# A change to a kernel

A Trainium2 kernel in Tile for eight cores. Each change is traced through the code before it is run; then its result is given, and at the end why.

## The inputs

From the reference program:

~~~python
kernel_name = 'mk_macaron_d1_jaxref_r8_bac1ad'
~~~

The reference program's inputs, by name, type and shape, before any split over the cores:

~~~text
L0_attn_x: bfloat16 [8, 256, 128]
L0_attn_norm_w: bfloat16 [128]
L0_attn_Wq: bfloat16 [128, 128]
L0_attn_bq: bfloat16 [128]
L0_attn_Wk: bfloat16 [128, 128]
L0_attn_bk: bfloat16 [128]
L0_attn_Wv: bfloat16 [128, 128]
L0_attn_bv: bfloat16 [128]
L0_attn_Wo: bfloat16 [128, 128]
L0_attn_bo: bfloat16 [128]
L0_ffn_w_gate: bfloat16 [128, 8]
L0_ffn_b_gate: bfloat16 [8]
L0_ffn_W1: bfloat16 [8, 128, 512]
L0_ffn_b1: bfloat16 [8, 512]
L0_ffn_W2: bfloat16 [8, 512, 128]
L0_ffn_b2: bfloat16 [8, 128]
~~~

## The kernel

This version passes the check below. Parts that the changes do not touch are left out, as marked.

~~~python
# ... lines 1 to 5 stand in the diff
BF16 = mybir.dt.bfloat16
ALU = mybir.AluOpType
ACT = mybir.ActivationFunctionType
# ... lines 9 to 34 stand in the diff
    LAT = {"PE": 0.2, "DVE": 0.15, "ACT": 0.16, "POOL": 0.1, "SP": 0.0}
# ... lines 36 to 46 stand in the diff
        for k in writes:
            if k in self.writer:
                o["deps"].add(self.writer[k])
            for r in self.readers.get(k, ()):
                o["deps"].add(r)
        o["deps"].discard(o["n"])
        for k in reads:
            self.readers.setdefault(k, []).append(o["n"])
        for k in writes:
            self.writer[k] = o["n"]
            self.readers[k] = []
        if bank:
            for k in writes[:slots]:
                self.alloc[k] = bank
# ... lines 61 to 136 stand in the diff
        for start, n, eng, dur in plan:
            if eng == "PE":
                while True:
                    rate = 0.00085 if t < cold else 0.00042
                    cols = min(224, int((start - margin - t - 0.016) / rate) // 16 * 16)
                    if cols < 64:
                        break
                    extra.append((t, None, cols, 0.0))
                    t += cols * rate + 0.016
                t = max(t, start + dur)
        return sorted(plan + extra, key=lambda r: (r[0], -1 if r[1] is None else r[1]))
def kernel(tc, ins, outs):
    nc = tc.nc
    out = outs[0]
    x_in = ins["L0_attn_x"]
    es = ExitStack()
    with es:
# ... lines 154 to 157 left out
        pools = {"A": psA, "B": psB, "C": psC}
        P = Plan({"A": 4, "B": 3})
        T = {}
        def S(name, shape, dt=FP32):
            if name in T:
                return T[name]
            T[name] = const.tile(list(shape), dt, name=name)
            return T[name]
        def psum(pool, name, shape, dt=FP32):
            T[name] = pools[pool].tile(list(shape), dt, name=name, tag=pool)
            return T[name]
        idle = psC.tile([128, 512], FP32, name="idle", tag="idle")
        ENG = {"DVE": nc.vector, "ACT": nc.scalar, "POOL": nc.gpsimd}
        def copy(eng, o, i):
            if eng == "ACT":
                nc.scalar.copy(o, i)
            else:
                ENG[eng].tensor_copy(o, i)
        def pe(dur, reads, writes, fn, bank=None, **kw):
            P.op((("PE", dur),), reads, writes, lambda e: fn(), bank, **kw)
        def dve(dur, reads, writes, fn, **kw):
            P.op((("DVE", dur),), reads, writes, lambda e: fn(), **kw)
        def act(dur, reads, writes, fn, **kw):
# ... lines 181 to 193 stand in the diff
        bgb = S("bgb", [128, E], BF16)
        b2r = S("b2r", [E, 128], BF16)
        wqkvo = S("wqkvo", [128, 4, 128], BF16)
        brow = S("brow", [5, 128], BF16)
        nwb = S("nwb", [128, 128], BF16)
        w1d, w2d = ins["L0_ffn_W1"], ins["L0_ffn_W2"]
        def row(nm):
# ... lines 201 to 258 stand in the diff
            nc.tensor.matmul(psg[:], onesb[:], wg[:], start=True, stop=True)
        pe(0.07, ("onesb", "wg"), ("psg",), sums, bank="B")
        dve(0.07, ("psg",), ("sneg",), lambda: nc.vector.tensor_scalar_mul(sneg[:], T["psg"][:], -1.0))
# ... lines 262 to 269 stand in the diff
            nc.gpsimd.affine_select(out=tri[:], in_=tri[:], compare_op=ALU.is_ge, fill=0.0, base=0,
                                    pattern=[[1, 128]], channel_multiplier=-1)
        pool(0.4, (), ("tri",), mk_tri)
        def cut(eng, p):
            if eng == "POOL":
                nc.gpsimd.affine_select(out=p[:], in_=p[:], compare_op=ALU.is_ge, fill=0.0, base=0,
                                        pattern=[[0, 4], [1, 128]], channel_multiplier=-1)
            else:
                nc.vector.tensor_tensor(p[:], p[:], tri[:].unsqueeze(1).to_broadcast([128, 4, 128]), ALU.mult)
# ... lines 279 to 291 stand in the diff
            dve(0.2, (kx,), ("st" + nm,), lambda: nc.vector.bn_stats(out=st[:], in_=x))
            dve(0.075, ("st" + nm,), ("mv" + nm,), lambda: nc.vector.bn_aggr(out=mv[:], in_=st[:]))
            dve(0.07, ("mv" + nm,), ("ve" + nm,), lambda: nc.vector.tensor_scalar(v[:], mv[:, 1:2], eps, None, ALU.add))
# ... lines 295 to 300 stand in the diff
            def tr():
# ... lines 302 to 309 stand in the diff
                copies(0.158, 0.131, (kx,), ("xh" + nm,), lambda: xh[:], lambda: x)
                P.op((("POOL", 0.41), ("DVE", 0.202)), (kx, "xh" + nm), ("xl" + nm,), lambda g: ENG[g].tensor_tensor(
                    xl[:], x, xh[:], ALU.subtract))
                parts = [(xh[:], "xh" + nm), (xl[:], "xl" + nm)]
            n = len(parts)
            xg = S("xg" + nm, [128, n, 128], BF16)
            def trg():
                pq = psum("B", "pq" + nm, [128, n, 128], BF16)
                for k in range(n):
                    nc.tensor.transpose(pq[:, k, :], parts[k][0], ident[:])
            pe(0.07 * n, tuple(k for _, k in parts) + ("ident",), ("pq" + nm,), trg, bank="B")
            copies(0.158 + 0.09 * (n - 1), 0.131 + 0.07 * (n - 1), ("pq" + nm,), ("xg" + nm,), lambda: xg[:], lambda: T["pq" + nm][:])
            def gate():
                pg = psum("B", "pg" + nm, [128, E])
                for k in range(n):
                    nc.tensor.matmul(pg[:], xg[:, k, :], wg[:], start=(k == 0), stop=(k == n - 1))
            pe(0.06 * n, ("xg" + nm, "wg"), ("pg" + nm,), gate, bank="B")
            lc = S("lc" + nm, [128, E])
            lg, mx, ix = S("lg" + nm, [128, E]), S("mx" + nm, [128, 8]), S("ix" + nm, [128, 8], mybir.dt.uint32)
            nmx, se, ex = S("nmx" + nm, [128, 1]), S("se" + nm, [128, 1]), S("ex" + nm, [128, E])
            ixf, hp, w = S("ixf" + nm, [128, 1]), S("hp" + nm, [128, 1]), S("w" + nm, [128, E])
            wb, wT, bias = S("wb" + nm, [128, E], BF16), S("wT" + nm, [E, 128], BF16), S("bias" + nm, [128, 128])
            dve(0.077, ("pg" + nm, "sneg", "mv" + nm), ("lc" + nm,), lambda: nc.vector.scalar_tensor_tensor(
                lc[:], sneg[:], T["mv" + nm][:, 0:1], T["pg" + nm][:], ALU.mult, ALU.add))
            dve(0.077, ("lc" + nm, "r" + nm, "bgb"), ("lg" + nm,), lambda: nc.vector.scalar_tensor_tensor(
                lg[:], lc[:], T["r" + nm][:], bgb[:], ALU.mult, ALU.add))
            dve(0.077, ("lg" + nm,), ("mx" + nm,), lambda: nc.vector.max(mx[:], lg[:]))
            dve(0.07, ("mx" + nm,), ("nmx" + nm,), lambda: nc.vector.tensor_scalar(
                nmx[:], mx[:, 0:1], -1.0, math.log(2.0), ALU.mult, ALU.add))
            act(0.29, ("lg" + nm, "nmx" + nm), ("ex" + nm, "se" + nm), lambda: nc.scalar.activation(
                ex[:], lg[:], ACT.Exp, bias=nmx[:], accum_out=se[:]))
# ... lines 341 to 343 left out
            dve(0.195, ("ixf" + nm, "hp" + nm, "iota8"), ("w" + nm,), lambda: nc.vector.tensor_scalar(
                w[:], iota8[:], ixf[:], hp[:], ALU.is_equal, ALU.mult))
            pool(0.15, ("w" + nm,), ("wb" + nm,), lambda: nc.gpsimd.tensor_copy(wb[:], w[:]))
            def trw():
                pw = psum("B", "pw" + nm, [E, 128], BF16)
                nc.tensor.transpose(pw[:], wb[:], ident[:])
            pe(0.07, ("wb" + nm, "ident"), ("pw" + nm,), trw, bank="B")
            copies(0.158, 0.131, ("pw" + nm,), ("wT" + nm,), lambda: wT[:], lambda: T["pw" + nm][:])
            def mmb():
                pc = psum("B", "pc" + nm, [128, 128])
                nc.tensor.matmul(pc[:], wT[:], b2r[:], start=True, stop=True)
# ... lines 355 to 379 stand in the diff
                dve(0.263, ("py" + q, "w" + nm, ki), (ko,), lambda o=o, q=q, e=e, i=i: nc.vector.scalar_tensor_tensor(
                    o, T["py" + q][:], w[:, e:e + 1], i, ALU.mult, ALU.add))
# ... lines 382 to 406 stand in the diff
                nc.tensor.transpose(pw[:, j, :], wqkvo[:, j, :], ident[:])
        pe(0.3, ("ident",) + tuple("wqkvo%d" % j for j in range(4)), ("pwT",), trq, bank="A")
        def trb():
            pbr = psum("B", "pbr", [128, 6], BF16)
            nc.tensor.transpose(pbr[:, 0:5], brow[:], ident[0:5, 0:5])
        pe(0.1, ("ident",) + tuple("brow%d" % j for j in range(5)), ("pbr",), trb, bank="B")
        bcol, bcolb = S("bcol", [128, 6]), S("bcolb", [128, 6], BF16)
        dve(0.07, ("pbr",), ("bcol",), lambda: nc.vector.tensor_copy(bcol[:, 0:5], T["pbr"][:, 0:5]))
        dve(0.07, ("pbr",), ("bcolb",), lambda: nc.vector.tensor_copy(bcolb[:, 0:5], T["pbr"][:, 0:5]))
# ... lines 416 to 421 stand in the diff
        copies(0.158, 0.131, ("pwT",), ("WTo",), lambda: WT[:, 3, :], lambda: T["pwT"][:, 3, :])
        bob = S("bob", [128, 128])
        def mmbo():
            pbo = psum("B", "pbo", [128, 128])
            nc.tensor.matmul(pbo[:], bcolb[:, 2:3].to_broadcast([128, 128]), WT[:, 3, :], start=True, stop=False)
            nc.tensor.matmul(pbo[:], bcolb[:, 3:4].to_broadcast([128, 128]), ident[:], start=False, stop=True)
# ... lines 428 to 437 stand in the diff
            def trx(s=s):
                pt = psum("B", "ptm" + s, [128, 128], BF16)
                nc.tensor.transpose(pt[:], T["nm" + s][:], ident[:])
            pe(0.07, ("nm" + s, "ident"), ("ptm" + s,), trx, bank="B")
            xcT = S("xcT" + s, [128, 128], BF16)
            copies(0.158, 0.131, ("ptm" + s,), ("xcT" + s,), lambda xcT=xcT: xcT[:], lambda s=s: T["ptm" + s][:])
            def mmqk(s=s, xcT=xcT):
                pk = psum("B", "pk" + s, [128, 2, 128])
                nc.tensor.matmul(pk[:, 0, :], WT[:, 0, :], xcT[:], start=True, stop=True)
                nc.tensor.matmul(pk[:, 1, :], WT[:, 1, :], xcT[:], start=True, stop=True)
            pe(0.14, ("WT", "xcT" + s), ("pk" + s,), mmqk, bank="B")
            def mmv(s=s, xcT=xcT):
# ... lines 450 to 480 stand in the diff
                nc.vector.tensor_reduce(hm[:], ident[:].rearrange("p (h d) -> p h d", d=8), AX.X, ALU.add)
        dve(0.2, ("ident",), ("hm",), mk_hm)
        nrm, top, thr = S("nrm", [H, 2, 2]), S("top", [H, 2]), S("thr", [H, 1])
        one16, over, fl = S("one16", [H, 1]), S("over", [H, 1]), S("fl", [1, 1])
        pool(0.1, (), ("thr",), lambda: nc.gpsimd.memset(thr[:], LIMIT ** 2))
        pool(0.1, (), ("one16",), lambda: nc.gpsimd.memset(one16[:], 1.0))
# ... lines 487 to 499 stand in the diff
        dve(0.07, ("top", "thr"), ("over",), lambda: nc.vector.scalar_tensor_tensor(
            over[:], top[:, 0:1], top[:, 1:2], thr[:], ALU.mult, ALU.is_gt))
        def mmf():
            pf = psum("B", "pf", [1, 1])
            nc.tensor.matmul(pf[:], over[:], one16[:], start=True, stop=True)
        pe(0.2, ("over", "one16"), ("pf",), mmf, bank="B")
        dve(0.07, ("pf",), ("fl",), lambda: nc.vector.tensor_scalar(fl[:], T["pf"][:], 1.0, None, ALU.min))
        def values(t, i):
            if i == 0:
                psum("B", "po%d" % t, [128, H, 9])
            for j in range(4):
                h = 4 * i + j
                for kt in range(t + 1):
                    nc.tensor.matmul(T["po%d" % t][:, h, :], T["P%d%d%d" % (t, i, kt)][:, j, :], T["va%d" % kt][:, h, :],
                                     start=(kt == 0), stop=(kt == t))
        def post(t):
            s = str(t)
            rec, ob, oT = S("rec" + s, [128, H]), S("ob" + s, [128, H, 8], BF16), S("oT" + s, [128, 128], BF16)
            dve(0.165, ("po" + s,), ("rec" + s,), lambda s=s, rec=rec: nc.vector.reciprocal(rec[:], T["po" + s][:, :, 8]))
            dve(0.202, ("po" + s, "rec" + s), ("ob" + s,), lambda s=s, rec=rec, ob=ob: nc.vector.tensor_tensor(
                ob[:], T["po" + s][:, :, 0:8], rec[:].unsqueeze(2).to_broadcast([128, H, 8]), ALU.mult))
            def tro(s=s, ob=ob):
                pt = psum("B", "pto" + s, [128, 128], BF16)
                nc.tensor.transpose(pt[:], ob[:].rearrange("p h d -> p (h d)"), ident[:])
            pe(0.1, ("ob" + s, "ident"), ("pto" + s,), tro, bank="B")
            copies(0.158, 0.131, ("pto" + s,), ("oT" + s,), lambda oT=oT: oT[:], lambda s=s: T["pto" + s][:])
            def mmo(s=s, oT=oT):
                pp = psum("B", "pp" + s, [128, 128])
                nc.tensor.matmul(pp[:], oT[:], WT[:, 3, :], start=True, stop=True)
            pe(0.07, ("oT" + s, "WTo"), ("pp" + s,), mmo, bank="B")
# ... lines 530 to 536 stand in the diff
                    names = [("%d%d%d" % (t, i, kt), slice(32 * i, 32 * i + 32)) for i in (2 * pair, 2 * pair + 1)]
                    def score(t=t, kt=kt, names=names):
# ... lines 539 to 545 stand in the diff
                        if kt == t:
                            P.op((("POOL", 0.58), ("DVE", 0.335)), ("P" + q, "tri"), ("P" + q,), lambda g, q=q: cut(g, T["P" + q]))
            for i in range(4):
                pe(0.11 * (t + 1), tuple("P%d%d%d" % (t, i, kt) for kt in range(t + 1)) + tuple("va%d" % kt for kt in range(t + 1)),
# ... lines 550 to 558 stand in the diff
                if n is None:
                    nc.tensor.matmul(idle[:, 0:eng], zero[:, 0:128], zero[:, 0:eng], start=True, stop=True)
                else:
                    P.ops[n]["fn"](eng)
        fls, fm, fi = S("fls", [1, 8]), S("fm", [1, 1]), S("fi", [1, 1], mybir.dt.int32)
        with tc.collective(replica_groups=[list(range(8))], shared_outs=[fls[:]], sems=1) as cc:
            (recv,) = cc.sems
            cc.remote_dma_broadcast_einops(fls[:].unsqueeze(2), fl[:], remote_sem=recv, repeat="R p f -> S p R f")
# ... lines 567 to 570 left out
        def gather(t, nm):
            every = S("every" + nm, [128, 8, 128], BF16)
            with tc.collective(replica_groups=[list(range(8))], shared_outs=[every[:]], sems=1) as cc:
                (recv,) = cc.sems
                cc.remote_dma_broadcast_einops(every[:], mine[t][:], remote_sem=recv, repeat="R p f -> S p R f")
# ... lines 576 to 579 left out
        with tc.If(unsafe > 0, preferred_fallthrough_block=False):
            P = Plan({})
            for t in range(2):
                for i in range(4):
                    ss, m = [], []
                    rows = slice(32 * i, 32 * i + 32)
                    for kt in range(t + 1):
                        q = "%d%d%d" % (t, i, kt)
                        sc = psum("A", "r" + q, [128, 4, 128])
                        for j in range(4):
                            nc.tensor.matmul(sc[:, j, :], T["qz%d" % t][rows, j, :], T["kT%d" % kt][rows, :], start=True, stop=True)
                        sd = S("sd%d" % kt, [128, 4, 128])
                        nc.vector.tensor_copy(sd[:], sc[:])
                        if kt == t:
                            nc.gpsimd.affine_select(out=sd[:], in_=sd[:], compare_op=ALU.is_ge, fill=-1e30, base=0,
                                                    pattern=[[0, 4], [-1, 128]], channel_multiplier=1)
                        mk = S("rm" + q, [128, 4])
                        nc.vector.tensor_reduce(mk[:], sd[:], AX.X, ALU.max)
                        ss.append(sd)
                        m.append(mk)
                    if t == 1:
                        nc.vector.tensor_tensor(m[0][:], m[0][:], m[1][:], ALU.max)
                    for kt in range(t + 1):
                        q = "%d%d%d" % (t, i, kt)
                        sd, pq = ss[kt], S("pq%d" % kt, [128, 4, 128], BF16)
                        nc.vector.tensor_tensor(sd[:], sd[:], m[0][:].unsqueeze(2).to_broadcast([128, 4, 128]), ALU.subtract)
                        nc.scalar.activation(pq[:], sd[:], ACT.Exp)
                        pp = psum("A", "rp" + q, [128, 4, 128], BF16)
                        for j in range(4):
                            nc.tensor.transpose(pp[:, j, :], pq[:, j, :], ident[:])
                        nc.vector.tensor_copy(T["P" + q][:], pp[:])
# ... lines 611 to 617 stand in the diff
            gather(1, "1")
~~~

## The check

Each version is built for the chip and then run in the instruction-level simulator with its race detector on. The run must end, and the outputs must be finite and agree with the reference within bounds. A version can fail by a data race, a semaphore race, a deadlock, NaN or inf, wrong values, a read of memory that it has not written, or a refusal by the build. The simulator fills memory that was never written with NaN and refuses most reads of bytes that still belong to an earlier tile. Tile gives a tile its slot at its first write; tiles of one tag take their slots in the order in which the code first writes them, while other ready work may be reordered; a deadlock over slots is found when the kernel is built.

## Change 1, to the kernel above

~~~diff
--- before.py
+++ after.py
@@ -1,5 +1,4 @@
 import math
-import re
 from contextlib import ExitStack
 from concourse import mybir
 FP32 = mybir.dt.float32
@@ -9,26 +8,29 @@
 AX = mybir.AxisListType
 E = 8
 H = 16
-NB = 4
+NB = 0
 COLD = 13.6
 LIMIT = 60.0
 MARGIN = 0.03
-AHEAD = (3.0, 0.0, 4.0, 0.0)
 RMS = (1.0 + 1e-6) ** -0.5
-BOOST = {
-    "P0": -7.0, "P1": -65.9, "W1s2": -0.7, "acc.a1": -18.2, "ixb1": -4.9, "kT0": -4.8, "kT1": -0.9, "lca0": -18.9,
-    "lcb1": -29.4, "mva0": -11.0, "mvb1": -44.5, "mxa1": 26.4, "nwc": -6.3, "pca1": -17.0, "ph.a0": -3.5,
-    "ph.b0": -7.3, "ph.b1": -95.9, "pl1": -3.5, "pl2": -35.0, "po1": -20.6, "pqb1": -4.8, "psg": 14.9,
-    "py.a0": -16.2, "py.a1": -25.0, "py.b0": -31.2, "s1": -12.1, "va1": 1.5, "xa0": -8.3, "xa1": 7.4, "xcT0": 9.5,
-}
-def group(k):
-    m = re.match(r"^(ph|h|py|acc)\d([ab]\d)$", k)
-    if m:
-        return m.group(1) + "." + m.group(2)
-    m = re.match(r"^(s|P)(\d)\d\d$", k)
-    if m:
-        return m.group(1) + m.group(2)
-    return k
+ORDER = """
+0 12 1 67 57 66 69 118 8 62 20 111 2 94 95A 14 4 112 87 6 17 13 113 49 75 88 89 119A 7 72 114 73 90 120 96 51 74 97
+3 121 9 16 115 15 29 122 5 23 91 37 38 123 98 70 116 43 117A 92 21 25 35 124 99 32 93D 100 102 126 71 53 50 77 18
+10 55 19 125 103 128 33 59 101 138 139A 140D 135 137D 136A 270 24 56 68 148 149A 58 60 150A 104 145 146D 147D 155
+105 141 158 143 168 165 127 268 39 31 106 78 107 11 269 156A 157A 159A 129 142 130 30 26 160A 175 54 166A 144 167D
+108A 185 45 131 132D 176A 28 177A 186A 187D 170A 163 161 178 179A 47 151 198 169A 41 44 65 164 180D 199A 162 40 109
+110D 200A 195 197D 188 189A 190A 34 152 196D 48 27 46 181 76 52 183 184 210 212A 42 22 207 209A 182 171 172 201 191
+133 211A 202 217 208A 227A 192 213 222 203 223 153 214 134A 154 230 218 219 173 220 231 224 221 80G 63 232 233 174
+204 205 193 194 215 234 235 206 236A 226 237 216 240A 241A 225 249 239D 243A 250 228 242D 251 83G 238 283 229A 288
+86D 252 271 272 79D 253 273 244A 245G 85D 254 255D 257 286 287G 246D 256 284 289 274 285G 260D 293 259D 262D 36
+258A 261A 247G 264D 291 275 276 290D 292D 248D 265G 294 314 295 315 263D 296 309 297 317 316G 277 298 312 278 318G
+310 299 303 300D 304 305 266G 301 313D 306 307 302 279 311G 319 329 336D 330 331 337D 338 308 320 280 81D 332 339A
+321 322 333 267G 334 82G 340 61 323 335A 341 324 342 343 355 356 325 281 326D 344 282 363 345 346 327 364 328 371
+348 379 359 388 395A 347 357 389 367 84G 349 350 390 380 365 396D 358 391 397 384 366 351 392 352D 360 375 398A 399
+400 393 394D 401 402 361 372 403 376 368 404 405 373 374 353 426 385 354D 406 407 362 414 418 369 419 381 377 422
+408 409 415 370 382 386 434 378 383 410 427 416 430 411A 412 387 417 413D 423 438 420 421 428 424 429 443 435 425
+431 432 64 433 439 436 440 444 437 441 442 445 446
+"""
 def input_shard_spec():
     return {"L0_attn_x": (("core_a", "core_b", "hbm"), None, None)}
 class Plan:
@@ -36,11 +38,9 @@
     def __init__(self, banks):
         self.ops, self.writer, self.readers = [], {}, {}
         self.banks, self.alloc, self.users = banks, {}, {}
-        self.extra = 0.0
-    def op(self, where, reads, writes, fn, bank=None, at=0.0, boost=0.0, slots=1, spare=None):
-        o = dict(where=where, fn=fn, at=at, deps=set(), succ=[], bank=bank, keys=set(reads) | set(writes),
-                 boost=boost + self.extra + BOOST.get(group(writes[0]), 0.0), n=len(self.ops), wr=writes, slots=slots,
-                 spare=self.writer[spare] if spare else None)
+    def op(self, where, reads, writes, fn, bank=None, at=0.0, slots=1):
+        o = dict(where=where, fn=fn, at=at, deps=set(), bank=bank, keys=set(reads) | set(writes),
+                 n=len(self.ops), wr=writes, slots=slots)
         for k in reads:
             if k in self.writer:
                 o["deps"].add(self.writer[k])
@@ -61,76 +61,34 @@
         self.ops.append(o)
         for k in o["keys"]:
             self.users.setdefault(k, []).append(o["n"])
-    def order(self):
-        ops = self.ops
-        for o in ops:
+    def given(self):
+        seq, eng = [], {}
+        for w in ORDER.split() or [str(n) for n in range(len(self.ops))]:
+            n = int(w.rstrip("PDAGS"))
+            seq.append(n)
+            eng[n] = {"P": "PE", "D": "DVE", "A": "ACT", "G": "POOL", "S": "SP"}.get(w[-1], self.ops[n]["where"][0][0])
+        return seq, eng
+    def place(self, seq, eng):
+        ops, free, end, result = self.ops, {e: 0.0 for e in self.LAT}, {}, []
+        last = {b: [None] * n for b, n in self.banks.items()}
+        for n in seq:
+            o, e = ops[n], eng[n]
+            t = max(o["at"], free[e])
             for d in o["deps"]:
-                ops[d]["succ"].append(o["n"])
-        for o in reversed(ops):
-            t = min(w[1] for w in o["where"])
-            lat = self.LAT[o["where"][0][0]]
-            o["path"] = t + max([lat + ops[s]["path"] for s in o["succ"]], default=0.0)
-            o["prio"] = o["path"] + o["boost"]
-        free = {e: 0.0 for e in self.LAT}
-        slots = {b: [0.0] * n for b, n in self.banks.items()}
-        held, left = {}, {k: len(self.users[k]) for k in self.alloc}
-        done, result, wait = {}, [], set(range(len(ops)))
-        ready = [o["n"] for o in ops if not o["deps"]]
-        missing = {o["n"]: len(o["deps"]) for o in ops}
-        while ready:
-            best = None
-            cands = []
-            for n in ready:
-                o = ops[n]
-                t0 = o["at"]
-                if o["bank"]:
-                    if len(slots[o["bank"]]) < o["slots"] + (o["spare"] is not None and o["spare"] not in done):
-                        continue
-                    t0 = max(t0, sorted(slots[o["bank"]])[o["slots"] - 1])
-                for eng, dur in o["where"]:
-                    t = max(t0, free[eng])
-                    for d in o["deps"]:
-                        e2, end = done[d]
-                        t = max(t, end + (self.LAT[e2] if (e2 != eng or eng in ("DVE", "POOL", "ACT")) else 0.0))
-                    cands.append((t, eng, dur, n))
-            assert cands, "no slot"
-            first = {}
-            for t, eng, dur, n in cands:
-                first[eng] = min(first.get(eng, 1e9), t)
-            t_min = min(first.values())
-            pick = [c for c in cands if c[0] <= t_min + 0.03]
-            ends = {}
-            for t, eng, dur, n in cands:
-                if n not in ends or t + dur < ends[n][0]:
-                    ends[n] = (t + dur, eng)
-            good = [c for c in pick if ends[c[3]][1] == c[1]] or None
-            if good is None:
-                pool = [c for c in cands if ends[c[3]][1] == c[1]]
-                tm = min(c[0] for c in pool)
-                good = [c for c in pool if c[0] <= tm + 0.03]
-            t, eng, dur, n = max(good, key=lambda c: (ops[c[3]]["prio"], -c[3]))
-            o = ops[n]
-            if o["bank"]:
-                for k in o["wr"][:o["slots"]]:
-                    slots[o["bank"]].remove(min(slots[o["bank"]]))
-                    held[k] = 0.0
-            free[eng] = t + dur
-            done[n] = (eng, t + dur)
-            result.append((t, n, eng, dur))
-            ready.remove(n)
-            for k in o["keys"]:
-                if k in left:
-                    left[k] -= 1
-                    held[k] = max(held.get(k, 0.0), t + dur + self.LAT[eng])
-                    if left[k] == 0:
-                        slots[self.alloc[k]].append(held[k])
-            for s in o["succ"]:
-                missing[s] -= 1
-                if missing[s] == 0:
-                    ready.append(s)
-        assert len(result) == len(ops), "stuck"
-        self.makespan = max(r[0] + r[3] for r in result)
-        result.sort(key=lambda r: (r[0], r[1]))
+                t = max(t, end[d] + (self.LAT[eng[d]] if eng[d] != e or e in ("DVE", "POOL", "ACT") else 0.0))
+            for k in o["wr"][:o["slots"]] if o["bank"] else ():
+                slot = last[o["bank"]]
+                when = [0.0 if u is None else max((end[m] + (0.0 if eng[m] == "PE" else self.LAT[eng[m]])
+                                                   if m in end else math.inf) for m in self.users[u]) for u in slot]
+                t = max(t, min(when))
+                slot[when.index(min(when))] = k
+            end[n] = t + dict(o["where"])[e]
+            if e != "SP":
+                free[e] = end[n]
+            result.append((t, n, e, dict(o["where"])[e]))
+        assert len(result) == len(ops) and max(end.values()) < math.inf, "stuck"
+        self.makespan = max(end.values())
+        result.sort(key=lambda r: r[0])
         return result
     def with_fill(self, plan, first, cold, margin):
         extra, t = [], first
@@ -181,13 +139,13 @@
             P.op((("ACT", dur),), reads, writes, lambda e: fn(), **kw)
         def pool(dur, reads, writes, fn, **kw):
             P.op((("POOL", dur),), reads, writes, lambda e: fn(), **kw)
-        def at_boost(b):
-            P.extra = b
         def copies(ta, td, reads, writes, o, i, **kw):
             P.op((("DVE", td), ("ACT", ta)), reads, writes, lambda e: copy(e, o(), i()), **kw)
         x0 = S("x0", [128, 2, 128], BF16)
         W1 = S("W1", [128, E, 512], BF16)
-        wl = S("wl", [1, NB, 512], BF16)
+        wl = S("wl", [1, max(NB, 1), 512], BF16)
+        W1s = S("W1s", [128, E, 512], BF16)
+        B8 = S("B8", [E, 512], BF16)
         Wl = S("Wl", [128, max(E - NB, 1), 512], BF16)
         W2 = S("W2", [128, E, 4, 128], BF16)
         wg = S("wg", [128, E], BF16)
@@ -201,58 +159,77 @@
             return ins[nm][:].rearrange("(o e) -> o e", o=1)
         clock = [8.9]
         chan = [9.8]
-        def load(keys, o, i, size, eng="SP"):
+        def load(keys, o, i, size, after=()):
             issue = clock[0]
             clock[0] += 0.38
             chan[0] = max(chan[0], issue + 1.0) + size
-            P.op((("SP", 0.0),), (), tuple("_" + k for k in keys), lambda e: nc.sync.dma_start(out=o, in_=i), at=issue, boost=1000.0 - issue)
+            P.op((("SP", 0.0),), after, tuple("_" + k for k in keys), lambda e: nc.sync.dma_start(out=o, in_=i), at=issue)
             for k in keys:
-                P.op((("SP", 0.0),), ("_" + k,), (k,), lambda e: None, at=chan[0] + 1.0, boost=0.0)
+                P.op((("SP", 0.0),), ("_" + k,), (k,), lambda e: None, at=chan[0] + 1.0)
         def load1(a, b):
-            load(["W1_%d" % e for e in range(a, b)], W1[0:127, a:b, :], w1d[a:b, 0:127, :].rearrange("e d m -> d e m"), 0.395 * (b - a))
+            load(["W1_%d" % e for e in range(a, b)], W1[:, a:b, :], w1d[a:b].rearrange("e d m -> d e m"), 0.395 * (b - a))
         def load2(a, b):
             load(["W2_%d" % e for e in range(a, b)], W2[:, a:b], w2d[a:b].rearrange("e (p t) d -> p e t d", t=4), 0.397 * (b - a))
         load(["x0"], x0[:], x_in[0].rearrange("(t p) d -> p t d", p=128), 0.364)
-        load(["wl"], wl[:], w1d[0:NB, 127, :].unsqueeze(0), 0.02)
-        load1(0, 2)
+        load(["B8"], B8[:], ins["L0_ffn_b1"][:, :], 0.03)
+        load1(0, 1)
         load(["wg"], wg[:], ins["L0_ffn_w_gate"][:, :], 0.06)
-        load(["b1"], W1[127:128, :, :], ins["L0_ffn_b1"][:, :].unsqueeze(0), 0.03)
         load(["bgb"], bgb[:], row("L0_ffn_b_gate").to_broadcast([128, E]), 0.06)
+        load(["b2r"], b2r[:], ins["L0_ffn_b2"][:, :], 0.03)
+        load1(1, 2)
         load2(0, 2)
         load1(2, 4)
         load2(2, 4)
         load1(4, 6)
-        if NB < E:
-            load(["Wl"], Wl[0:127], w1d[NB:E, 127, :].unsqueeze(0).to_broadcast([127, E - NB, 512]), 0.394 * (E - NB))
         load2(4, 6)
         load1(6, 8)
         load2(6, 8)
+        load(["b1"], W1s[127:128, :, :], ins["L0_ffn_b1"][:, :].unsqueeze(0), 0.03)
+        if NB:
+            load(["wl"], wl[:], w1d[0:NB, 127, :].unsqueeze(0), 0.02)
+        def loadl(k):
+            load(["Wl%d" % (k // 4)], Wl[0:127, k - NB:k - NB + 4], w1d[k:k + 4, 127, :].unsqueeze(0).to_broadcast([127, 4, 512]), 0.394 * 4)
+        if NB < 4:
+            loadl(0)
         for j, nm in enumerate(("Wq", "Wk", "Wv", "Wo")):
             load(["wqkvo%d" % j], wqkvo[:, j, :], ins["L0_attn_" + nm][:, :], 0.19)
+        for j, nm in enumerate(("attn_bq", "attn_bk", "attn_bv", "attn_bo", "attn_norm_w")):
+            load(["brow%d" % j], brow[j:j + 1, :], row("L0_" + nm), 0.02)
+        load(["nwb"], nwb[:], row("L0_attn_norm_w").to_broadcast([128, 128]), 0.1)
+        if NB < 8:
+            loadl(4)
         zero = S("zero", [128, 512], BF16)
-        dve(0.3, (), ("zero",), lambda: nc.vector.memset(zero[:], 0.0), boost=99)
+        dve(0.3, (), ("zero",), lambda: nc.vector.memset(zero[:], 0.0))
         mhalf = S("mhalf", [128, 1])
-        dve(0.06, (), ("mhalf",), lambda: nc.vector.memset(mhalf[:], -0.5), boost=98)
+        dve(0.06, (), ("mhalf",), lambda: nc.vector.memset(mhalf[:], -0.5))
         warm = S("warm", [128, 1])
-        act(1.4, ("mhalf",), ("warm",), lambda: nc.scalar.activation(warm[:], mhalf[:], ACT.Exp), boost=99)
+        act(1.4, ("mhalf",), ("warm",), lambda: nc.scalar.activation(warm[:], mhalf[:], ACT.Exp))
         ones = S("ones", [1, 128], BF16)
-        dve(0.15, (), ("ones",), lambda: nc.vector.memset(ones[:], 1.0), boost=97)
-        for k in ("a0", "a1", "b0", "b1"):
+        dve(0.15, (), ("ones",), lambda: nc.vector.memset(ones[:], 1.0))
+        xA = S("xA", [128, 2, 128], BF16)
+        for k in ("b0", "b1"):
             S("xT" + k, [128, 128], BF16)
-            dve(0.15, (), ("xT" + k,), lambda k=k: nc.vector.memset(T["xT" + k][:], 1.0), boost=50)
+            dve(0.15, (), ("xT" + k,), lambda k=k: nc.vector.memset(T["xT" + k][:], 1.0))
         identf = S("identf", [128, 128])
         def mk_identf():
             nc.gpsimd.memset(identf[:], 0.0)
             nc.gpsimd.affine_select(out=identf[:], in_=identf[:], compare_op=ALU.not_equal, fill=1.0, base=0,
                                     pattern=[[-1, 128]], channel_multiplier=1)
-        pool(1.0, (), ("identf",), mk_identf, boost=99)
+        pool(1.0, (), ("identf",), mk_identf)
         iota8 = S("iota8", [128, E])
         pool(0.1, (), ("iota8",), lambda: nc.gpsimd.iota(iota8[:], pattern=[[1, E]], base=0, channel_multiplier=0,
-                                                         allow_small_or_imprecise_dtypes=True), boost=60)
+                                                         allow_small_or_imprecise_dtypes=True))
         ident = S("ident", [128, 128], BF16)
         dve(0.135, ("identf",), ("ident",), lambda: nc.vector.tensor_copy(ident[:], identf[:]))
+        b1c = S("b1c", [128, 4, E])
+        def trb1():
+            pb = psum("B", "pb1", [128, 4, E], BF16)
+            for mt in range(4):
+                nc.tensor.transpose(pb[:, mt, :], B8[:, mt::4], ident[0:E, 0:E])
+        pe(0.3, ("B8", "ident"), ("pb1",), trb1, bank="B")
+        dve(0.1, ("pb1",), ("b1c",), lambda: nc.vector.tensor_copy(b1c[:], T["pb1"][:]))
         onesb = S("onesb", [128, 128], BF16)
-        pool(0.2, (), ("onesb",), lambda: nc.gpsimd.memset(onesb[:], 1.0), boost=55)
+        pool(0.2, (), ("onesb",), lambda: nc.gpsimd.memset(onesb[:], 1.0))
         sneg = S("sneg", [128, E])
         def sums():
             psg = psum("B", "psg", [128, E])
@@ -262,8 +239,6 @@
         jm = S("jm", [128, 4])
         dve(0.2, ("ident",), ("jm",), lambda: nc.vector.tensor_reduce(
             jm[:], ident[:].rearrange("p (i j d) -> p j i d", i=4, j=4), AX.XY, ALU.add))
-        jmb = S("jmb", [128, 4, 128], BF16)
-        pool(0.55, ("jm",), ("jmb",), lambda: nc.gpsimd.tensor_copy(jmb[:], jm[:].unsqueeze(2).to_broadcast([128, 4, 128])))
         tri = S("tri", [128, 128], BF16)
         def mk_tri():
             nc.gpsimd.memset(tri[:], 1.0)
@@ -279,13 +254,6 @@
         for t in range(2):
             S("va%d" % t, [128, H, 9], BF16)
             pool(0.15, (), ("va%d" % t,), lambda t=t: nc.gpsimd.memset(T["va%d" % t][:], 1.0))
-        def gload(key, o, i, at):
-            pool(0.53, (), ("_" + key,), lambda: nc.gpsimd.dma_start(out=o, in_=i), at=at)
-            P.op((("SP", 0.0),), ("_" + key,), (key,), lambda e: None, at=chan[0] + 1.2)
-        gload("b2r", b2r[:], ins["L0_ffn_b2"][:, :], 13.0)
-        for j, nm in enumerate(("attn_bq", "attn_bk", "attn_bv", "attn_bo", "attn_norm_w")):
-            gload("brow%d" % j, brow[j:j + 1, :], row("L0_" + nm), 13.2)
-        gload("nwb", nwb[:], row("L0_attn_norm_w").to_broadcast([128, 128]), 13.4)
         def norm(x, kx, eps, nm, odt, ready=()):
             st, mv, v, r = S("st" + nm, [128, 6]), S("mv" + nm, [128, 2]), S("ve" + nm, [128, 1]), S("r" + nm, [128, 1])
             n = S("n" + nm, [128, 128], odt)
@@ -295,6 +263,23 @@
             pool(0.505, ("ve" + nm, "mhalf"), ("r" + nm,), lambda: nc.gpsimd.tensor_tensor(r[:], v[:], mhalf[:], ALU.pow))
             dve(0.256, (kx, "mv" + nm, "r" + nm), ("n" + nm,), lambda: nc.vector.tensor_scalar(
                 n[:], x, mv[:, 0:1], r[:], ALU.subtract, ALU.mult))
+        def hidden(e):
+            h = S("h%da" % e, [128, 4, 256], BF16)
+            for half in range(2):
+                q = "%d%s" % (e, "xy"[half])
+                def up(q=q, half=half):
+                    ph = psum("A", "ph" + q, [128, 2, 256])
+                    for k in range(2):
+                        nc.tensor.matmul(ph[:, k, :], W1[:, e, 2 * half + k::4], xA[:], start=True, stop=True)
+                pe(0.264, ("W1_%d" % e, "xTa0", "xTa1"), ("ph" + q,), up, bank="A")
+                for k in range(2):
+                    mt = 2 * half + k
+                    def relu(g, q=q, k=k, mt=mt):
+                        if g == "ACT":
+                            nc.scalar.activation(h[:, mt, :], T["ph" + q][:, k, :], ACT.Relu, bias=b1c[:, mt, e:e + 1])
+                        else:
+                            nc.vector.tensor_scalar(h[:, mt, :], T["ph" + q][:, k, :], b1c[:, mt, e:e + 1], 0.0, ALU.add, ALU.max)
+                    P.op((("ACT", 0.295), ("DVE", 0.331)), ("ph" + q, "b1c"), ("h%da%d" % (e, mt),), relu)
         def ffn(x, kx, dst, kd, f, t):
             nm = "%s%d" % (f, t)
             norm(x, kx, 1e-5, nm, BF16)
@@ -302,8 +287,11 @@
                 pt = psum("B", "pt" + nm, [128, 128], BF16)
                 nc.tensor.transpose(pt[:], T["n" + nm][:], ident[:])
             pe(0.07, ("n" + nm, "ident"), ("pt" + nm,), tr, bank="B")
-            xT = T["xT" + nm]
-            copies(0.158, 0.131, ("pt" + nm,), ("xT" + nm,), lambda: xT[0:127, :], lambda: T["pt" + nm][0:127, :])
+            xT = T["xT" + nm] if f == "b" else None
+            if f == "a":
+                copies(0.158, 0.131, ("pt" + nm,), ("xT" + nm,), lambda: xA[:, t, :], lambda: T["pt" + nm][:])
+            else:
+                copies(0.158, 0.131, ("pt" + nm,), ("xT" + nm,), lambda: xT[0:127, :], lambda: T["pt" + nm][0:127, :])
             parts = [(x, kx)]
             if f == "b":
                 xh, xl = S("xh" + nm, [128, 128], BF16), S("xl" + nm, [128, 128], BF16)
@@ -355,25 +343,24 @@
             pe(0.07, ("wT" + nm, "b2r"), ("pc" + nm,), mmb, bank="B")
             copies(0.158, 0.198, ("pc" + nm,), ("bias" + nm,), lambda: bias[:], lambda: T["pc" + nm][:])
             acc = [S("acc%d" % k + nm, [128, 128]) for k in range(2)]
+            yield
             for e in range(E):
                 q = "%d%s" % (e, nm)
-                h = S("h" + q, [128, 4, 128], BF16)
-                def up(e=e, q=q):
-                    ph = psum("A", "ph" + q, [128, 4, 128])
-                    for mt in range(4):
-                        nc.tensor.matmul(ph[:, mt, :], W1[:, e, mt::4], xT[:], start=True, stop=True)
-                def relu(eng, h=h, q=q):
-                    if eng == "ACT":
-                        nc.scalar.activation(h[:], T["ph" + q][:], ACT.Relu)
-                    else:
-                        nc.vector.tensor_scalar(h[:], T["ph" + q][:], 0.0, None, ALU.max)
-                pe(0.27, ("W1s%d" % e, "b1", "xT" + nm), ("ph" + q,), up, bank="A")
-                P.op((("ACT", 0.478),), ("ph" + q,), ("h" + q,), relu)
+                if f == "a":
+                    h, kh = T["h%da" % e][:, :, 128 * t:128 * t + 128], tuple("h%da%d" % (e, mt) for mt in range(4))
+                else:
+                    h, kh = S("h" + q, [128, 4, 128], BF16), ("h" + q,)
+                    def up(e=e, q=q):
+                        ph = psum("A", "ph" + q, [128, 4, 128])
+                        for mt in range(4):
+                            nc.tensor.matmul(ph[:, mt, :], W1s[:, e, mt::4], xT[:], start=True, stop=True)
+                    pe(0.27, ("W1s%d" % e, "b1", "xT" + nm), ("ph" + q,), up, bank="A")
+                    act(0.478, ("ph" + q,), kh, lambda h=h, q=q: nc.scalar.activation(h[:], T["ph" + q][:], ACT.Relu))
                 def down(e=e, q=q, h=h):
                     py = psum("B", "py" + q, [128, 128])
                     for mt in range(4):
                         nc.tensor.matmul(py[:], h[:, mt, :], W2[:, e, mt, :], start=(mt == 0), stop=(mt == 3))
-                pe(0.27, ("h" + q, "W2_%d" % e), ("py" + q,), down, bank="B", spare="w" + nm)
+                pe(0.27, kh + ("W2_%d" % e,), ("py" + q,), down, bank="B")
                 ka = "acc%d" % (e % 2) + nm
                 i, ki = (x, kx) if e == 0 else (bias[:], "bias" + nm) if e == 1 else (acc[e % 2][:], ka)
                 o, ko = (dst, kd) if e == E - 1 else (acc[e % 2][:], ka)
@@ -382,25 +369,29 @@
                 if e == E - 2:
                     dve(0.202, ("acc0" + nm, "acc1" + nm), ("acc1" + nm,), lambda: nc.vector.tensor_tensor(
                         acc[1][:], acc[0][:], acc[1][:], ALU.add))
+                yield
         for e in range(E):
             k = "W1_%d" % e
             if e < NB:
                 def spread(e=e):
                     pl = psum("A", "pl%d" % e, [128, 512])
                     nc.tensor.matmul(pl[:], ones[:], wl[:, e, :], start=True, stop=True)
-                pe(0.43 if e == 0 else 0.22, ("ones", "wl"), ("pl%d" % e,), spread, bank="A", at=0.0 if e == 0 else COLD)
+                pe(0.43, ("ones", "wl"), ("pl%d" % e,), spread, bank="A")
                 dve(0.602, (k, "pl%d" % e), ("W1s%d" % e,), lambda e=e: nc.vector.tensor_tensor(
-                    W1[0:127, e, :], W1[0:127, e, :], T["pl%d" % e][0:127, :], ALU.subtract), at=12.9 if e == 0 else 0.0)
+                    W1s[0:127, e, :], W1[0:127, e, :], T["pl%d" % e][0:127, :], ALU.subtract))
             else:
-                P.op((("DVE", 0.335), ("POOL", 1.45)), (k, "Wl"), ("W1s%d" % e,), lambda g, e=e: ENG[g].tensor_tensor(
-                    W1[0:127, e, :], W1[0:127, e, :], Wl[0:127, e - NB, :], ALU.subtract))
+                P.op((("DVE", 0.335), ("POOL", 1.45)), (k, "Wl%d" % (e // 4)), ("W1s%d" % e,), lambda g, e=e: ENG[g].tensor_tensor(
+                    W1s[0:127, e, :], W1[0:127, e, :], Wl[0:127, e - NB, :], ALU.subtract))
         x1 = [S("x1%d" % t, [128, 128]) for t in range(2)]
         x2 = [S("x2%d" % t, [128, 128]) for t in range(2)]
         mine = [S("mine%d" % t, [128, 128], BF16) for t in range(2)]
-        for t in range(2):
-            at_boost(AHEAD[0] if t == 0 else 0.0)
-            ffn(x0[:, t, :], "x0", x1[t][:], "x1%d" % t, "a", t)
-        at_boost(0.0)
+        rest = [ffn(x0[:, t, :], "x0", x1[t][:], "x1%d" % t, "a", t) for t in range(2)]
+        for r in rest:
+            next(r)
+        for e in range(E):
+            hidden(e)
+            for r in rest:
+                next(r)
         def trq():
             pw = psum("A", "pwT", [128, 4, 128], BF16)
             for j in range(4):
@@ -416,6 +407,9 @@
         nwc, nwr, WT = S("nwc", [128, 1]), S("nwr", [128, 128]), S("WT", [128, 4, 128], BF16)
         dve(0.07, ("bcol",), ("nwc",), lambda: nc.vector.tensor_scalar_mul(nwc[:], bcol[:, 4:5], RMS))
         pool(0.49, ("nwb",), ("nwr",), lambda: nc.gpsimd.tensor_scalar(nwr[:], nwb[:], RMS, None, ALU.mult))
+        bqj, jm8 = S("bqj", [128, 4]), S("jm8", [128, 4])
+        dve(0.07, ("jm",), ("jm8",), lambda: nc.vector.tensor_scalar_mul(jm8[:], jm[:], 8.0 ** -0.5))
+        dve(0.07, ("bcol", "jm8"), ("bqj",), lambda: nc.vector.tensor_scalar_mul(bqj[:], jm8[:], bcol[:, 0:1]))
         bq8 = S("bq8", [128, 1])
         dve(0.07, ("bcol",), ("bq8",), lambda: nc.vector.tensor_scalar_mul(bq8[:], bcol[:, 0:1], 8.0 ** -0.5))
         dve(0.325, ("pwT", "nwc"), ("WT",), lambda: nc.vector.tensor_scalar(WT[:, 0:3, :], T["pwT"][:, 0:3, :], nwc[:], None, ALU.mult))
@@ -428,10 +422,8 @@
         pe(0.14, ("bcolb", "WTo", "ident"), ("pbo",), mmbo, bank="B")
         copies(0.158, 0.198, ("pbo",), ("bob",), lambda: bob[:], lambda: T["pbo"][:])
         for t in range(2):
-            at_boost(AHEAD[1] if t == 0 else 0.0)
             s = str(t)
-            qk = S("qk" + s, [128, 2, 128], BF16)
-            T["qT" + s], T["kT" + s] = qk[:, 0, :], qk[:, 1, :]
+            S("kT" + s, [128, 128], BF16)
             S("qz" + s, [128, 4, 128], BF16)
             S("res" + s, [128, 128])
             norm(x1[t][:], "x1" + s, 1e-11 / (1.0 + 1e-6), "m" + s, BF16)
@@ -450,31 +442,30 @@
                 pv = psum("B", "pv" + s, [128, 128])
                 nc.tensor.matmul(pv[:], xcT[:], WT[:, 2, :], start=True, stop=True)
             pe(0.07, ("WT", "xcT" + s), ("pv" + s,), mmv, bank="B")
-            def mkq(e, s=s):
-                if e == "ACT":
-                    nc.scalar.activation(T["qT" + s], T["pk" + s][:, 0, :], ACT.Identity, bias=bq8[:], scale=8.0 ** -0.5)
-                else:
-                    nc.vector.tensor_scalar(T["qT" + s], T["pk" + s][:, 0, :], bcol[:, 0:1], 8.0 ** -0.5, ALU.add, ALU.mult)
             def mkk(e, s=s):
                 if e == "ACT":
-                    nc.scalar.activation(T["kT" + s], T["pk" + s][:, 1, :], ACT.Identity, bias=bcol[:, 1:2])
+                    nc.scalar.activation(T["kT" + s][:], T["pk" + s][:, 1, :], ACT.Identity, bias=bcol[:, 1:2])
                 else:
-                    nc.vector.tensor_scalar(T["kT" + s], T["pk" + s][:, 1, :], bcol[:, 1:2], None, ALU.add)
-            P.op((("DVE", 0.258), ("ACT", 0.251)), ("pk" + s, "bcol", "bq8"), ("qT" + s,), mkq)
-            P.op((("ACT", 0.251), ("DVE", 0.258)), ("pk" + s, "bcol"), ("kT" + s,), mkk)
-            dve(0.335, ("qT" + s, "jmb"), ("qz" + s,), lambda s=s: nc.vector.tensor_tensor(
-                T["qz" + s][:], T["qT" + s].unsqueeze(1).to_broadcast([128, 4, 128]), jmb[:], ALU.mult))
+                    nc.vector.tensor_scalar(T["kT" + s][:], T["pk" + s][:, 1, :], bcol[:, 1:2], None, ALU.add)
+            def mkq(e, j, s=s):
+                if e == "ACT":
+                    nc.scalar.activation(T["qz" + s][:, j, :], T["pk" + s][:, 0, :], ACT.Identity, bias=bqj[:, j:j + 1], scale=jm8[:, j:j + 1])
+                else:
+                    nc.vector.tensor_scalar(T["qz" + s][:, j, :], T["pk" + s][:, 0, :], jm8[:, j:j + 1], bqj[:, j:j + 1], ALU.mult, ALU.add)
+            for j in range(4):
+                P.op((("DVE", 0.198), ("ACT", 0.2)), ("pk" + s, "jm8", "bqj"), ("qz%s%d" % (s, j),), lambda e, j=j, mkq=mkq: mkq(e, j))
+            P.op((("ACT", 0.2), ("DVE", 0.198)), ("pk" + s, "bcol"), ("kT" + s,), mkk)
             copies(0.158, 0.198, ("pv" + s,), ("va" + s,), lambda s=s: T["va" + s][:, :, 0:8],
                    lambda s=s: T["pv" + s][:].rearrange("p (h d) -> p h d", d=8))
             xa, xb = S("xa" + s, [128, 128]), S("xb" + s, [128, 128])
             P.op((("POOL", 0.763), ("DVE", 0.202)), ("x1" + s, "mvm" + s, "rm" + s), ("xa" + s,), lambda g, s=s, t=t, xa=xa: ENG[g].tensor_scalar(
-                xa[:], x1[t][:], T["mvm" + s][:, 0:1], T["rm" + s][:], ALU.subtract, ALU.mult), boost=-3)
+                xa[:], x1[t][:], T["mvm" + s][:, 0:1], T["rm" + s][:], ALU.subtract, ALU.mult))
             P.op((("POOL", 0.41), ("DVE", 0.202)), ("xa" + s, "nwr"), ("xa" + s,), lambda g, xa=xa: ENG[g].tensor_tensor(
-                xa[:], xa[:], nwr[:], ALU.mult), boost=-3)
+                xa[:], xa[:], nwr[:], ALU.mult))
             P.op((("POOL", 0.41), ("DVE", 0.202)), ("x1" + s, "bob"), ("xb" + s,), lambda g, t=t, xb=xb: ENG[g].tensor_tensor(
-                xb[:], x1[t][:], bob[:], ALU.add), boost=-3)
+                xb[:], x1[t][:], bob[:], ALU.add))
             P.op((("POOL", 0.41), ("DVE", 0.202)), ("xa" + s, "xb" + s), ("res" + s,), lambda g, s=s, xa=xa, xb=xb: ENG[g].tensor_tensor(
-                T["res" + s][:], xa[:], xb[:], ALU.add), boost=-3)
+                T["res" + s][:], xa[:], xb[:], ALU.add))
         hm = S("hm", [128, H], BF16)
         def mk_hm():
             with nc.allow_low_precision(reason="zeros and ones"):
@@ -487,13 +478,14 @@
         for t in range(2):
             s = str(t)
             sq = S("sq" + s, [128, 2, 128], BF16)
-            P.op((("POOL", 0.75), ("ACT", 0.295)), ("qT" + s, "kT" + s), ("sq" + s,), lambda g, s=s, sq=sq: (
-                nc.scalar.activation(sq[:], T["qk" + s][:], ACT.Square) if g == "ACT" else
-                nc.gpsimd.tensor_tensor(sq[:], T["qk" + s][:], T["qk" + s][:], ALU.mult)))
+            act(0.2, ("pk" + s, "bq8"), ("sqq" + s,), lambda s=s, sq=sq: nc.scalar.activation(
+                sq[:, 0, :], T["pk" + s][:, 0, :], ACT.Square, bias=bq8[:], scale=8.0 ** -0.5))
+            act(0.2, ("pk" + s, "bcol"), ("sqk" + s,), lambda s=s, sq=sq: nc.scalar.activation(
+                sq[:, 1, :], T["pk" + s][:, 1, :], ACT.Square, bias=bcol[:, 1:2]))
             def mmn(s=s, sq=sq):
                 pn = psum("B", "pn" + s, [H, 2, 128])
                 nc.tensor.matmul(pn[:], hm[:], sq[:], start=True, stop=True)
-            pe(0.13, ("hm", "sq" + s), ("pn" + s,), mmn, bank="B")
+            pe(0.13, ("hm", "sqq" + s, "sqk" + s), ("pn" + s,), mmn, bank="B")
             dve(0.335, ("pn" + s,), ("nrm" + s,), lambda s=s, t=t: nc.vector.tensor_reduce(
                 nrm[:, t, :], T["pn" + s][:], AX.X, ALU.max))
         dve(0.07, ("nrm0", "nrm1"), ("top",), lambda: nc.vector.tensor_tensor(top[:], nrm[:, 0, :], nrm[:, 1, :], ALU.max))
@@ -530,7 +522,6 @@
             dve(0.202, ("pp" + s, "res" + s), ("x2" + s,), lambda s=s, t=t: nc.vector.tensor_tensor(
                 x2[t][:], T["pp" + s][:], T["res" + s][:], ALU.add))
         for t in range(2):
-            at_boost(AHEAD[2] if t == 0 else 0.0)
             s = str(t)
             for kt in range(t + 1):
                 for pair in range(2):
@@ -539,7 +530,7 @@
                         for q, rows in names:
                             ps = psum("A", "s" + q, [128, 4, 128])
                             nc.tensor.matmul(ps[:], T["kT%d" % kt][rows, :], T["qz%d" % t][rows], start=True, stop=True)
-                    pe(0.43, ("kT%d" % kt, "qz" + s), tuple("s" + q for q, _ in names), score, bank="A", slots=2)
+                    pe(0.43, ("kT%d" % kt,) + tuple("qz%s%d" % (s, j) for j in range(4)), tuple("s" + q for q, _ in names), score, bank="A", slots=2)
                     for q, _ in names:
                         S("P" + q, [128, 4, 128], BF16)
                         act(0.478, ("s" + q,), ("P" + q,), lambda q=q: nc.scalar.activation(T["P" + q][:], T["s" + q][:], ACT.Exp))
@@ -550,9 +541,8 @@
                    ("po" + s,), lambda t=t, i=i: values(t, i), bank="B" if i == 0 else None)
             post(t)
         for t in range(2):
-            at_boost(AHEAD[3] if t == 0 else 0.0)
-            ffn(x2[t][:], "x2%d" % t, mine[t][:], "mine%d" % t, "b", t)
-        plan = P.with_fill(P.order(), 9.3, COLD, MARGIN)
+            list(ffn(x2[t][:], "x2%d" % t, mine[t][:], "mine%d" % t, "b", t))
+        plan = P.with_fill(P.place(*P.given()), 9.3, COLD, MARGIN)
         print("planned", P.makespan)
         with tc.manual_schedule():
             for _, n, eng, dur in plan:
@@ -611,7 +601,7 @@
                     values(t, i)
                 post(t)
             for t in range(2):
-                ffn(x2[t][:], "x2%d" % t, mine[t][:], "mine%d" % t, "b", t)
+                list(ffn(x2[t][:], "x2%d" % t, mine[t][:], "mine%d" % t, "b", t))
             for o in P.ops:
                 o["fn"](o["where"][0][0])
             gather(0, "0")
~~~

### Trace

**Step 1. The diff in order.**
- `NB = 0`; `BOOST`, `AHEAD` and `group` go. `ORDER` is a fixed string of op numbers with optional engine letters.
- `Plan.op` loses boosts and spare. `given` and `place` replace `order`.
- New tiles: `W1s` [128,8,512] bf16, `B8` [8,512], `xA` [128,2,128], `b1c`, `bqj`, `jm8`. `qT`, `qk` and `jmb` go, and `kT` becomes its own tile.
- Loads are reordered, `W1` takes all 128 rows, and gpsimd loads move to sync. Row 127 of `W1s` takes `b1`.
- All `boost=` arguments go, including `boost=99` on the `zero` memset.
- `hidden(e)` serves both token tiles of ffn "a" with tag A PSUM [128,2,256]. `ffn` becomes a generator.
- q, k, square and score are rewritten. The planner call becomes `P.place(*P.given())`.

**Step 2. Do the generators run the right number of trips?** For "a", the first `next(r)` stops at the `yield` before the loop. Eight further calls run e=0 to e=7, each stopping at the trailing `yield`. The ninth call therefore ends at a yield, with no StopIteration, and e=7 writes `dst`. For "b", `list(...)` drains it, also in the fallback branch. `hidden(e)` precedes body e, so `T["h%da"]` exists. This closes.

**Step 3. Is the bias path of `hidden` right?** `B8[:, mt::4]` is [8,128], and its transpose puts b1[e, 4p+mt] at `b1c[p, mt, e]`. `W1[:, e, mt::4]` yields hidden unit 4p+mt on partition p, and W2's `(p t)` layout agrees. `ph` is 2*256*4 = 2048 bytes, one bank. The transposes write 8 bf16 each at unit step, an even count starting on 4 bytes, which the Trainium skill's PSUM page accepts. The moving operand `xA[:]` has 256 columns for a 256-column output. Values agree.

**Step 4. Is the q and k rewrite the same arithmetic?** `jm8` is jm/sqrt(8) and `bqj` is jm8*bq, so `qz` = jm*(q+bq)/sqrt(8). The squares use `bq8` and `bcol` with the same scale. `kT` is a [128,128] tile, which the fallback slices as `T["kT%d" % kt][rows, :]`. No fault here.

**Step 5. Which op is which number in `ORDER`?** Counting in registration order with NB=0:
- x0 0-1, B8 2-3, W1_0 4-5, wg 6-7, bgb 8-9, b2r 10-11, W1_1 12-13.
- Six two-key loads: 14-16, 17-19, 20-22, 23-25, 26-28, 29-31; then W2 6 and 7 as 32-34.
- b1 35-36, Wl0 37-38, wqkvo 39-46, brow 47-56, nwb 57-58, Wl1 59-60.
- zero 61, mhalf 62, warm 63, ones 64, xTb0 65, xTb1 66, identf 67, iota8 68, ident 69, pb1 70, b1c 71, onesb 72, psg 73, sneg 74, jm 75, tri 76, va 77-78.
- The eight W1s subtractions 79-86, then bn_stats of a0 at 87.

A cross-check: the tokens 79D, 80G, 81D, 82G, 83G, 84G, 85D, 86D carry exactly the DVE or POOL choice of those subtractions, and 93D and 95A fall on `copies` ops. The numbering holds.

**Step 6. Who reads `zero`, and does the plan know?** The reader is `nc.tensor.matmul(idle[:, 0:eng], zero[:, 0:128], zero[:, 0:eng], start=True, stop=True)`, emitted for entries with `n is None`. Those come from `with_fill` as `extra.append((t, None, cols, 0.0))`. They are not ops and have no `deps`, so `place` sees no reader of the key `zero`. In the earlier planner `boost=99` favoured the memset; now only its place in `ORDER` decides.

**Step 7. Where does op 61 stand?** It stands in "... 334 82G 340 61 323 335A ...", far along the string. `place` gives it `t = max(o["at"], free[e])` with at=0 and e = DVE. Tokens before it on DVE include 87 and 88, which wait for x0. x0 arrives at 8.9 + 1.0 + 0.364 + 1.0 = 11.264, so op 61 cannot start before that. Many more DVE tokens precede it (336D, 337D, 338, 332), which depend on much later results. Its start is thus well past 11.46.

**Step 8. When does the first fill matmul come?** The first PE token is 118, the gate transpose of a1: a1's norm occupies 111-115, its transpose 116, its copy 117A, then 118. It reads x0, so it starts no earlier than 11.264. In `with_fill`, t = `first` = 9.3 and the rate is 0.00085 below COLD. (11.264 - 0.03 - 9.3 - 0.016)/0.00085 is about 2256, so cols = min(224, ...) = 224 and an entry at 9.3 is appended. The next entries come every 0.2064: 9.506, 9.713, and so on, about nine before op 118.

**Step 9. Does anything write `zero` before those entries?** The sort is by start time, so the entries at 9.3 onward come before op 61. They are emitted inside `tc.manual_schedule()` in that order. The only printed write of `zero` is `nc.vector.memset(zero[:], 0.0)` in op 61's function. A dependency tracked from program order makes the late memset wait for the reads, not the reads for the memset. The fill matmuls therefore read SBUF bytes that no instruction has written. Lines 154 to 157 are left out, but `zero` is created after them by `S("zero", ...)`, so they cannot write it.

**Step 10. Remaining places.** `warm` (63) also moves late, but nobody reads it. `ones` (64) has no reader with NB=0. `mhalf` 62 and its readers stay ordered by deps. xTb0 and xTb1 (65, 66) share keys with their copies, so row 127 of ones is written first. `W1s` row 127 is ordered by key `b1`, which `up` reads. Slots of tags A and B follow `place`; a deadlock there cannot be totalled fully and would be only a possibility.

**Step 11. Weighing.** The `zero` read before its memset is certain on every schedule, because it follows from the fixed string and start-time sort. The `idle` result is never used, so wrong output values are not the first symptom; the unwritten read is. The builder might object to a tile with no write yet, which would still be the same fault. The forecast is a read of never-written memory.

Verdict before the run: it reads memory that it has not written, or goes out of bounds (chance of passing: 6 in 100).

### Result

The version read memory that it had not written, or went out of bounds.

~~~text
concourse.bass_interp.WorkerFailure: Worker process crashed during simulation: 1 (exit code 1), 2 (exit code 1), 3 (exit code 1), 7 (exit code 1), 8 (exit code 1)
Worker 1 raised RuntimeError: Attempt to read data for sbuf tensor zero_120 (id: 18) accessed memory that's uninitialized
(The other workers' errors are in this exception's `raised`, and on stderr.)
~~~

## Trying a fix

Steps 6 to 9 found this: `zero_120` in the message is the tile `zero`, read by the `idle` fills before op 61 writes it. A repair must supply the write first. Token 61 in `ORDER` alone places it, so the token moves to the front; op numbers stay.

~~~diff
--- before.py
+++ after.py
@@ -15,5 +15,5 @@
 RMS = (1.0 + 1e-6) ** -0.5
 ORDER = """
-0 12 1 67 57 66 69 118 8 62 20 111 2 94 95A 14 4 112 87 6 17 13 113 49 75 88 89 119A 7 72 114 73 90 120 96 51 74 97
+61 0 12 1 67 57 66 69 118 8 62 20 111 2 94 95A 14 4 112 87 6 17 13 113 49 75 88 89 119A 7 72 114 73 90 120 96 51 74 97
 3 121 9 16 115 15 29 122 5 23 91 37 38 123 98 70 116 43 117A 92 21 25 35 124 99 32 93D 100 102 126 71 53 50 77 18
 10 55 19 125 103 128 33 59 101 138 139A 140D 135 137D 136A 270 24 56 68 148 149A 58 60 150A 104 145 146D 147D 155
@@ -26,5 +26,5 @@
 258A 261A 247G 264D 291 275 276 290D 292D 248D 265G 294 314 295 315 263D 296 309 297 317 316G 277 298 312 278 318G
 310 299 303 300D 304 305 266G 301 313D 306 307 302 279 311G 319 329 336D 330 331 337D 338 308 320 280 81D 332 339A
-321 322 333 267G 334 82G 340 61 323 335A 341 324 342 343 355 356 325 281 326D 344 282 363 345 346 327 364 328 371
+321 322 333 267G 334 82G 340 323 335A 341 324 342 343 355 356 325 281 326D 344 282 363 345 346 327 364 328 371
 348 379 359 388 395A 347 357 389 367 84G 349 350 390 380 365 396D 358 391 397 384 366 351 392 352D 360 375 398A 399
 400 393 394D 401 402 361 372 403 376 368 404 405 373 374 353 426 385 354D 406 407 362 414 418 369 419 381 377 422
~~~

Op 61 has no dependency, so `place` starts it at 0.0, and the first fill stands at 9.3; the memset is emitted first and the fills wait for it. The token still occurs once, so the count assert holds. Later DVE starts may move by up to 0.3, which can reorder PSUM slots of tags A and B, but `place` still respects their last users. A second fault hidden by this early stop is the larger risk. Chance of passing: 82 in 100.

The patched version passed the check.

The pass confirms that the early write of `zero` was missing and that no second fault was hidden behind the early stop; the patched version was not run on a chip. The patch cures the fault, adds no dependency to the plan and gives up no part of the change. What remains to mend is `with_fill`: its fills are still unknown to `place`, so another `ORDER` could move token 61 late again.

## Why change 1 failed

The deciding rule is that a read must follow a write in emitted order; it comes from the code and the message. Before the change `order` took ready ops by earliest start, within 0.03, and `boost` only chose among those. A memset with nothing to wait for therefore came long before 9.3, ahead of the same untracked read. On a chip the fills would multiply leftover bytes into `idle`, which no printed line reads, so only the checker objects (not run).

The trace in hindsight. Steps 6 to 9 decided it, and by the real cause.

One detail is false. Step 7 lists "338, 332" among the DVE tokens. Counted through, 332 is the POOL `pow` of `norm` for b0, and 338 is its PE gate transpose; 336D and 337D are DVE. The conclusion stands on 87 alone.

Step 8's "about nine before op 118" holds for the entries after the one at 9.3. Op 118 starts at 11.264; nine fills of 224 columns end at 11.1576, and 0.0604/0.00085 still allows one of 64, so there are ten in all.

The first result settles that the build accepted the late memset. It also settles step 10's slot doubt for the failing `ORDER` string: a deadlock over slots is found when the kernel is built, and that version reached the simulator. The patched version, with token 61 moved, passed as well. Step 9 used the left-out lines 154 to 157 only to exclude a writer, soundly, since `zero` is created later.

To carry over. When a planner's priorities are replaced by a fixed order, look for emitted instructions that are not ops in its dependency graph, such as filler matmuls, and check that the writer of their operands is placed before the first of them.
